# A change to a kernel

A Trainium2 kernel in Tile. Each change is traced through the code before it is run; then its result is given, and at the end why.

## The inputs

The reference program's inputs, by name, type and shape:

~~~text
x: float32 [64, 128, 128]
ctx_768: float32 [64, 77, 96]
L0_xattn_w_q: float32 [128, 1024]
L0_xattn_w_kv: float32 [96, 2048]
L0_xattn_w_out: float32 [1024, 128]
L0_xattn_b_out: float32 [128]
L0_ffn_router_w: float32 [8, 128]
L0_ffn_w1: float32 [8, 176, 128]
L0_ffn_w2: float32 [8, 128, 176]
L0_ffn_w3: float32 [8, 176, 128]
L0_ffn_sw1: float32 [176, 128]
L0_ffn_sw2: float32 [128, 176]
L0_ffn_sw3: float32 [176, 128]
~~~

## The kernel

This version passes the check below.

~~~python
from contextlib import ExitStack
import concourse.bass as bass
import concourse.tile as tile
from concourse import mybir
from concourse._compat import with_exitstack
from concourse.masks import make_identity
F32 = mybir.dt.float32
AF = mybir.ActivationFunctionType
ALU = mybir.AluOpType
AX = mybir.AxisListType
B, NQ, D = 64, 128, 128
NKV, DC = 77, 96
NH, HD = 16, 64
INNER = NH * HD
NCHUNK = INNER // 128
E, I = 8, 176
IR = I - 128
HI = 64 + IR
NPAIR = E // 2
G = 4
NG = B // G
T = G * NQ
TK = G * NKV
EPS = 1e-5
AHEAD = 2
LEAST = 2.0**-126
SCALE = HD ** -0.5
@with_exitstack
def xattn_moe_kernel(
    ctx: ExitStack,
    tc: tile.TileContext,
    x: bass.AP,
    ctxT: bass.AP,
    w_q: bass.AP,
    w_kv: bass.AP,
    w_out: bass.AP,
    b_out: bass.AP,
    rwT: bass.AP,
    w13: bass.AP,
    w2f: bass.AP,
    w2r: bass.AP,
    sw13: bass.AP,
    sw2: bass.AP,
    out: bass.AP,
):
    nc = tc.nc
    PSUM = bass.MemoryType.PSUM
    const = ctx.enter_context(tc.tile_pool(name="const", bufs=1))
    grp = ctx.enter_context(tc.tile_pool(name="grp", bufs=2))
    bat = ctx.enter_context(tc.tile_pool(name="bat", bufs=2))
    ffn = ctx.enter_context(tc.tile_pool(name="ffn", bufs=2))
    small = ctx.enter_context(tc.tile_pool(name="small", bufs=3))
    ps_s = ctx.enter_context(tc.tile_pool(name="ps_s", bufs=2, space=PSUM))
    ps_g = ctx.enter_context(tc.tile_pool(name="ps_g", bufs=4, space=PSUM))
    ident = const.tile([128, 128], F32, name="ident")
    make_identity(nc, ident)
    mhalf = const.tile([128, G], F32, name="mhalf")
    nc.gpsimd.memset(mhalf, -0.5)
    rank = const.tile([128, G, E], F32, name="rank")
    for e in range(E):
        nc.gpsimd.memset(rank[:, :, e : e + 1], float(E - e))
    wq_sb = const.tile([D, INNER], F32, name="wq_sb")
    wkv_sb = const.tile([DC, 2 * INNER], F32, name="wkv_sb")
    wo_sb = const.tile([128, NCHUNK, D], F32, name="wo_sb")
    bo_sb = const.tile([128, D], F32, name="bo_sb")
    rw_sb = const.tile([D, E], F32, name="rw_sb")
    w13_sb = const.tile([D, NPAIR, 6, 128], F32, name="w13_sb")
    w2f_sb = const.tile([128, E, D], F32, name="w2f_sb")
    w2r_sb = const.tile([HI, NPAIR, 2 * D], F32, name="w2r_sb")
    sw13_sb = const.tile([D, 2 * I], F32, name="sw13_sb")
    sw2f_sb = const.tile([128, D], F32, name="sw2f_sb")
    sw2r_sb = const.tile([IR, D], F32, name="sw2r_sb")
    def load_inputs(g):
        xg = grp.tile([128, G, D], F32, tag="xg", name=f"xg_{g}", bufs=3)
        nc.sync.dma_start(out=xg, in_=x[g * G : (g + 1) * G].rearrange("b t d -> t b d"))
        cT = grp.tile([DC, TK], F32, tag="cT", name=f"cT_{g}", bufs=3)
        nc.sync.dma_start(out=cT, in_=ctxT[:, g * TK : (g + 1) * TK])
        return xg, cT
    first = load_inputs(0)
    nc.scalar.dma_start(out=wq_sb, in_=w_q)
    nc.gpsimd.dma_start(out=wkv_sb[:, :INNER], in_=w_kv[:, :INNER])
    nc.gpsimd.dma_start(out=wkv_sb[:, INNER:], in_=w_kv[:, INNER:])
    nc.scalar.dma_start(out=wo_sb, in_=w_out.rearrange("(c p) d -> p c d", p=128))
    nc.scalar.dma_start(out=bo_sb, in_=b_out.rearrange("(o d) -> o d", o=1).broadcast_to([128, D]))
    nc.gpsimd.dma_start(out=rw_sb, in_=rwT)
    nc.gpsimd.dma_start(out=w13_sb, in_=w13)
    nc.gpsimd.dma_start(out=w2f_sb, in_=w2f)
    nc.gpsimd.dma_start(out=w2r_sb, in_=w2r)
    nc.gpsimd.dma_start(out=sw13_sb, in_=sw13)
    nc.gpsimd.dma_start(out=sw2f_sb, in_=sw2[:128])
    nc.gpsimd.dma_start(out=sw2r_sb, in_=sw2[128:])
    def bank(name, p=128):
        return ps_g.tile([128, 512], F32, tag="g", name=name)[:p]
    def layernorm_T(src, tag, name):
        st = small.tile([128, G, 6], F32, tag="st", name=f"st_{name}")
        mv = small.tile([128, G, 2], F32, tag="mv", name=f"mv_{name}")
        for b in range(G):
            nc.vector.bn_stats(st[:, b, :], src[:, b, :])
        for b in range(G):
            nc.vector.bn_aggr(mv[:, b, :], st[:, b, :])
        ve = small.tile([128, G], F32, tag="ve", name=f"ve_{name}")
        nc.vector.tensor_scalar(ve, mv[:, :, 1], EPS, None, ALU.add)
        rs = small.tile([128, G], F32, tag="rs", name=f"rs_{name}")
        nc.gpsimd.tensor_tensor(rs, ve, mhalf, ALU.pow)
        xn = grp.tile([128, G, D], F32, tag="xn", name=f"xn_{name}")
        for b in range(G):
            nc.vector.tensor_scalar(
                xn[:, b, :], src[:, b, :], mv[:, b, 0:1], rs[:, b : b + 1], ALU.subtract, ALU.mult
            )
        pt = bank(f"pxT_{name}")
        for b in range(G):
            nc.tensor.transpose(pt[:, b * 128 : (b + 1) * 128], xn[:, b, :], ident)
        xT = grp.tile([D, T], F32, tag=tag, name=f"{tag}_{name}")
        nc.scalar.copy(xT, pt)
        return xT
    def project(g, xg, cT):
        xb = grp.tile([128, G, D], F32, tag="xb", name=f"xb_{g}")
        nc.gpsimd.tensor_tensor(
            xb, xg, bo_sb.rearrange("p (o d) -> p o d", o=1).broadcast_to([128, G, D]), ALU.add
        )
        xnT = layernorm_T(xg, "xnT", f"a{g}")
        qT = grp.tile([128, NCHUNK, T], F32, tag="qT", name=f"qT_{g}")
        kT = grp.tile([128, NCHUNK, TK], F32, tag="kT", name=f"kT_{g}")
        for c in range(NCHUNK):
            cs = slice(c * 128, (c + 1) * 128)
            pq = bank(f"pq_{g}_{c}")
            nc.tensor.matmul(pq, wq_sb[:, cs], xnT, start=True, stop=True)
            nc.scalar.copy(qT[:, c, :], pq)
            pk = bank(f"pk_{g}_{c}")
            nc.tensor.matmul(pk[:, :TK], wkv_sb[:, cs], cT, start=True, stop=True)
            nc.vector.tensor_copy(kT[:, c, :], pk[:, :TK])
        return xb, qT, kT
    def over_keys(a):
        return a.rearrange("p r (j o) -> p r j o", o=1).broadcast_to([128, 2, 4, NKV])
    def attention(g, cT, xb, qT, kT):
        x1 = grp.tile([128, G, D], F32, tag="x1", name=f"x1_{g}")
        held = {}
        def scores(b, t):
            n = f"{g}_{b}_{t}"
            ts, ks = slice(b * NQ, (b + 1) * NQ), slice(b * NKV, (b + 1) * NKV)
            ps = ps_s.tile([128, 2, 512], F32, tag="s", name=f"ps_{n}")
            for j in range(4):
                c = 4 * t + j
                for r in range(2):
                    hs = slice(r * HD, (r + 1) * HD)
                    nc.tensor.matmul(
                        ps[:, r, j * NKV : (j + 1) * NKV], qT[hs, c, ts], kT[hs, c, ks], start=True, stop=True
                    )
            sc = ps[:, :, : 4 * NKV].rearrange("p r (j k) -> p r j k", k=NKV)
            mx = small.tile([128, 2, 4], F32, tag="mx", name=f"mx_{n}")
            nc.vector.tensor_reduce(mx, sc, AX.X, ALU.max)
            at = bat.tile([128, 2, 4, NKV], F32, tag="at", name=f"at_{n}", bufs=4)
            nc.vector.tensor_tensor(at, sc, over_keys(mx), ALU.subtract)
            nc.scalar.activation(at, at, AF.Exp, scale=SCALE)
            sm = small.tile([128, 2, 4], F32, tag="sm", name=f"sm_{n}")
            nc.vector.tensor_reduce(sm, at, AX.X, ALU.add)
            ri = small.tile([128, 2, 4], F32, tag="ri", name=f"ri_{n}")
            nc.vector.reciprocal(ri, sm)
            nc.gpsimd.tensor_tensor(at, at, over_keys(ri), ALU.mult)
            return at
        def values(b):
            v = bat.tile([NKV, INNER], F32, tag="v", name=f"v_{g}_{b}", bufs=3)
            for h in range(2):
                pv = bank(f"pv_{g}_{b}_{h}", NKV)
                nc.tensor.matmul(
                    pv,
                    cT[:, b * NKV : (b + 1) * NKV],
                    wkv_sb[:, INNER + h * 512 : INNER + (h + 1) * 512],
                    start=True,
                    stop=True,
                )
                nc.scalar.copy(v[:, h * 512 : (h + 1) * 512], pv)
            oT = bat.tile([128, NCHUNK, NQ], F32, tag="oT", name=f"oT_{g}_{b}", bufs=3)
            return v, oT
        def transposed(b, t, at):
            n = f"{g}_{b}_{t}"
            aT = bat.tile([NKV, 4, 2, NQ], F32, tag="aT", name=f"aT_{n}", bufs=3)
            for jj in range(2):
                pa = bank(f"pa_{n}_{jj}", NKV)
                for k in range(4):
                    nc.tensor.transpose(pa[:, k * NQ : (k + 1) * NQ], at[:, k % 2, 2 * jj + k // 2, :], ident)
                dst = aT[:, 2 * jj : 2 * jj + 2].rearrange("p j r q -> p (j r q)")
                if jj == 0:
                    nc.scalar.copy(dst, pa)
                else:
                    nc.vector.tensor_copy(dst, pa)
            return aT
        def weighted(b, t, aT):
            v, oT = held[b]
            po = bank(f"po_{g}_{b}_{t}")
            for j in range(4):
                for r in range(2):
                    h = 8 * t + 2 * j + r
                    nc.tensor.matmul(
                        po[r * HD : (r + 1) * HD, j * NQ : (j + 1) * NQ],
                        v[:, h * HD : (h + 1) * HD],
                        aT[:, j, r, :],
                        start=True,
                        stop=True,
                    )
            nc.scalar.copy(oT[:, 4 * t : 4 * t + 4, :].rearrange("p c q -> p (c q)"), po)
        def project_out(b):
            oT = held[b][1]
            py = bank(f"py_{g}_{b}")
            for c in range(NCHUNK):
                nc.tensor.matmul(py[:, :D], oT[:, c, :], wo_sb[:, c, :], start=(c == 0), stop=(c == NCHUNK - 1))
            nc.vector.tensor_tensor(x1[:, b, :], py[:, :D], xb[:, b, :], ALU.add)
        units = [(b, t) for b in range(G) for t in range(2)]
        at, aT = {}, {}
        for i in range(len(units) + AHEAD + 2):
            if i < len(units):
                b, t = units[i]
                at[i] = scores(b, t)
                if t == 0:
                    held[b] = values(b)
            k = i - AHEAD
            if 0 <= k < len(units):
                aT[k] = transposed(*units[k], at.pop(k))
            k -= 1
            if 0 <= k < len(units):
                weighted(*units[k], aT.pop(k))
            k -= 1
            if 0 <= k < len(units) and units[k][1] == 1:
                project_out(units[k][0])
        return x1
    def gates(g, x2T):
        shape = [128, G, E]
        def wide(a):
            return a.rearrange("p (b o) -> p b o", o=1).broadcast_to(shape)
        def t3(tag):
            return small.tile(shape, F32, tag=tag, name=f"{tag}_{g}", bufs=2)
        def t2(tag):
            return small.tile([128, G], F32, tag=tag, name=f"{tag}_{g}", bufs=2)
        pl = bank(f"pl_{g}")
        for b in range(G):
            nc.tensor.matmul(
                pl[:, b * E : (b + 1) * E], x2T[:, b * NQ : (b + 1) * NQ], rw_sb, start=True, stop=True
            )
        lg = t3("lg")
        nc.vector.tensor_copy(lg.rearrange("p b e -> p (b e)"), pl[:, : G * E])
        m = t2("gm")
        nc.vector.tensor_reduce(m, lg, AX.X, ALU.max)
        sc = t3("gsc")
        nc.vector.tensor_tensor(sc, lg, wide(m), ALU.subtract)
        nc.scalar.activation(sc, sc, AF.Exp)
        s = t2("gs")
        nc.vector.tensor_reduce(s, sc, AX.X, ALU.add)
        ri = t2("gri")
        nc.vector.reciprocal(ri, s)
        nc.vector.tensor_tensor(sc, sc, wide(ri), ALU.mult)
        nc.vector.scalar_tensor_tensor(sc, sc, LEAST, sc, ALU.is_ge, ALU.mult)
        def first_max(src, k):
            mk = t2(f"gm{k}")
            nc.vector.tensor_reduce(mk, src, AX.X, ALU.max)
            eq = t3(f"geq{k}")
            nc.vector.tensor_tensor(eq, src, wide(mk), ALU.is_equal)
            nc.vector.tensor_tensor(eq, eq, rank, ALU.mult)
            ik = t2(f"gi{k}")
            nc.vector.tensor_reduce(ik, eq, AX.X, ALU.max)
            nc.vector.tensor_tensor(eq, eq, wide(ik), ALU.is_equal)
            return eq
        one = first_max(sc, 1)
        rest = t3("grest")
        nc.vector.scalar_tensor_tensor(rest, one, -2.0, sc, ALU.mult, ALU.add)
        two = first_max(rest, 2)
        gate = t3("gate")
        nc.vector.tensor_tensor(gate, one, two, ALU.add)
        nc.vector.tensor_tensor(gate, gate, lg, ALU.mult)
        return gate
    def feed_forward(g, x1, x2T, gate):
        def hidden(p):
            shared = p == NPAIR
            hs = []
            for i in range(2 if shared else 3):
                if shared:
                    m = 128 if i == 0 else IR
                    l1 = sw13_sb[:, i * 128 : i * 128 + m]
                    l3 = sw13_sb[:, I + i * 128 : I + i * 128 + m]
                else:
                    m = 128 if i < 2 else HI
                    l1 = w13_sb[:, p, 2 * i, :m]
                    l3 = w13_sb[:, p, 2 * i + 1, :m]
                n = f"{g}_{p}_{i}"
                p1 = bank(f"p1_{n}", m)
                nc.tensor.matmul(p1, l1, x2T, start=True, stop=True)
                p3 = bank(f"p3_{n}", m)
                nc.tensor.matmul(p3, l3, x2T, start=True, stop=True)
                a = ffn.tile([128, T], F32, tag="a", name=f"a_{n}", bufs=3)[:m]
                nc.scalar.activation(a, p1, AF.Silu)
                h = ffn.tile([128, T], F32, tag=f"h{i}", name=f"h_{n}")[:m]
                nc.vector.tensor_tensor(h, a, p3, ALU.mult)
                hs.append(h)
            return hs
        def combined(p, hs):
            shared = p == NPAIR
            for b in range(G):
                ts = slice(b * NQ, (b + 1) * NQ)
                py = bank(f"pf_{g}_{p}_{b}")
                if shared:
                    nc.tensor.matmul(py[:, :D], hs[0][:, ts], sw2f_sb, start=True, stop=False)
                    nc.tensor.matmul(py[:, :D], hs[1][:, ts], sw2r_sb, start=False, stop=True)
                    nc.vector.tensor_tensor(x1[:, b, :], py[:, :D], x1[:, b, :], ALU.add)
                    continue
                nc.tensor.matmul(py[:, : 2 * D], hs[2][:, ts], w2r_sb[:, p, :], start=True, stop=False)
                for k in range(2):
                    nc.tensor.matmul(
                        py[:, k * D : (k + 1) * D], hs[k][:, ts], w2f_sb[:, 2 * p + k, :], start=False, stop=(k == 1)
                    )
                for k in range(2):
                    e = 2 * p + k
                    nc.vector.scalar_tensor_tensor(
                        x1[:, b, :], py[:, k * D : (k + 1) * D], gate[:, b, e : e + 1], x1[:, b, :], ALU.mult, ALU.add
                    )
        hs = hidden(0)
        for p in range(NPAIR + 1):
            ahead = hidden(p + 1) if p < NPAIR else None
            combined(p, hs)
            hs = ahead
        nc.sync.dma_start(out=out[g * G : (g + 1) * G].rearrange("b t d -> t b d"), in_=x1)
    cT = first[1]
    projected = project(0, *first)
    for g in range(NG):
        loaded = load_inputs(g + 1) if g + 1 < NG else None
        x1 = attention(g, cT, *projected)
        if loaded is not None:
            cT = loaded[1]
            projected = project(g + 1, *loaded)
        x2T = layernorm_T(x1, "x2T", f"f{g}")
        gate = gates(g, x2T)
        feed_forward(g, x1, x2T, gate)
def _laid_out(inputs):
    import numpy as np
    a = {k: np.asarray(v) for k, v in inputs.items()}
    f = np.float32
    w1, w3 = (a[f"L0_ffn_{n}"].transpose(2, 0, 1) for n in ("w1", "w3"))
    w13 = np.zeros((D, NPAIR, 6, 128), f)
    for k, w in enumerate((w1, w3)):
        for r in range(2):
            w13[:, :, 2 * r + k, :] = w[:, r::2, :128]
            w13[:, :, 4 + k, 64 * r : 64 * r + IR] = w[:, r::2, 128:]
    w2 = a["L0_ffn_w2"].transpose(2, 0, 1)
    w2r = np.zeros((HI, NPAIR, 2 * D), f)
    for r in range(2):
        w2r[64 * r : 64 * r + IR, :, r * D : (r + 1) * D] = w2[128:, r::2, :]
    return {
        "x": a["x"],
        "ctxT": a["ctx_768"].transpose(2, 0, 1).reshape(DC, B * NKV),
        "w_q": a["L0_xattn_w_q"],
        "w_kv": a["L0_xattn_w_kv"],
        "w_out": a["L0_xattn_w_out"],
        "b_out": a["L0_xattn_b_out"],
        "rwT": a["L0_ffn_router_w"].T,
        "w13": w13,
        "w2f": w2[:128],
        "w2r": w2r,
        "sw13": np.concatenate([a["L0_ffn_sw1"].T, a["L0_ffn_sw3"].T], axis=1),
        "sw2": a["L0_ffn_sw2"].T,
    }
def kernel(**inputs):
    import numpy as _np
    import concourse.bacc as _bacc
    import concourse.tile as _tile
    from concourse.bass_utils import run_bass_kernel_spmd as _run
    nc = _bacc.Bacc("TRN2", target_bir_lowering=False, num_devices=1)
    arrays, args = {}, []
    for name, v in _laid_out(inputs).items():
        v = _np.ascontiguousarray(v)
        arrays[f"in_{name}_dram"] = v
        args.append(nc.dram_tensor(f"in_{name}_dram", v.shape, mybir.dt.from_np(v.dtype), kind="ExternalInput").ap())
    out = nc.dram_tensor("out_0_dram", (B, NQ, D), F32, kind="ExternalOutput").ap()
    with _tile.TileContext(nc) as tc:
        xattn_moe_kernel(tc, *args, out)
    r = _run(nc, [arrays], core_ids=[0])
    return r.results[0]["out_0_dram"]
~~~

## The check

Each version is built for the chip and then run in the instruction-level simulator with its race detector on. The run must end, and the outputs must be finite and agree with the reference within bounds. A version can fail by a data race, a semaphore race, a deadlock, NaN or inf, wrong values, a read of memory that it has not written, or a refusal by the build. The simulator fills memory that was never written with NaN and refuses most reads of bytes that still belong to an earlier tile. Tile gives a tile its slot at its first write; tiles of one tag take their slots in the order in which the code first writes them, while other ready work may be reordered; a deadlock over slots is found when the kernel is built.

## Change 1, to the kernel above

~~~diff
--- before.py
+++ after.py
@@ -31,8 +31,9 @@
     tc: tile.TileContext,
     x: bass.AP,
     ctxT: bass.AP,
-    w_q: bass.AP,
-    w_kv: bass.AP,
+    wqT: bass.AP,
+    wkT: bass.AP,
+    w_v: bass.AP,
     w_out: bass.AP,
     b_out: bass.AP,
     rwT: bass.AP,
@@ -59,8 +60,10 @@
     rank = const.tile([128, G, E], F32, name="rank")
     for e in range(E):
         nc.gpsimd.memset(rank[:, :, e : e + 1], float(E - e))
-    wq_sb = const.tile([D, INNER], F32, name="wq_sb")
-    wkv_sb = const.tile([DC, 2 * INNER], F32, name="wkv_sb")
+    wqT_sb = const.tile([HD, NH, D], F32, name="wqT_sb")
+    wkT_sb = const.tile([HD, NH, DC], F32, name="wkT_sb")
+    wkq_sb = const.tile([DC, NH, D], F32, name="wkq_sb")
+    wv_sb = const.tile([DC, INNER], F32, name="wv_sb")
     wo_sb = const.tile([128, NCHUNK, D], F32, name="wo_sb")
     bo_sb = const.tile([128, D], F32, name="bo_sb")
     rw_sb = const.tile([D, E], F32, name="rw_sb")
@@ -77,9 +80,9 @@
         nc.sync.dma_start(out=cT, in_=ctxT[:, g * TK : (g + 1) * TK])
         return xg, cT
     first = load_inputs(0)
-    nc.scalar.dma_start(out=wq_sb, in_=w_q)
-    nc.gpsimd.dma_start(out=wkv_sb[:, :INNER], in_=w_kv[:, :INNER])
-    nc.gpsimd.dma_start(out=wkv_sb[:, INNER:], in_=w_kv[:, INNER:])
+    nc.scalar.dma_start(out=wqT_sb, in_=wqT.rearrange("(h p) d -> p h d", p=HD))
+    nc.gpsimd.dma_start(out=wkT_sb, in_=wkT.rearrange("(h p) d -> p h d", p=HD))
+    nc.gpsimd.dma_start(out=wv_sb, in_=w_v)
     nc.scalar.dma_start(out=wo_sb, in_=w_out.rearrange("(c p) d -> p c d", p=128))
     nc.scalar.dma_start(out=bo_sb, in_=b_out.rearrange("(o d) -> o d", o=1).broadcast_to([128, D]))
     nc.gpsimd.dma_start(out=rw_sb, in_=rwT)
@@ -113,39 +116,52 @@
         xT = grp.tile([D, T], F32, tag=tag, name=f"{tag}_{name}")
         nc.scalar.copy(xT, pt)
         return xT
+    def fold_weights():
+        for q in range(NH // 4):
+            pw = bank(f"pw_{q}", DC)
+            for k in range(4):
+                h = 4 * q + k
+                nc.tensor.matmul(pw[:, k * D : (k + 1) * D], wkT_sb[:, h, :], wqT_sb[:, h, :], start=True, stop=True)
+            dst = wkq_sb[:, 4 * q : 4 * q + 4, :].rearrange("p h d -> p (h d)")
+            if q % 2 == 0:
+                nc.scalar.copy(dst, pw)
+            else:
+                nc.vector.tensor_copy(dst, pw)
     def project(g, xg, cT):
         xb = grp.tile([128, G, D], F32, tag="xb", name=f"xb_{g}")
         nc.gpsimd.tensor_tensor(
             xb, xg, bo_sb.rearrange("p (o d) -> p o d", o=1).broadcast_to([128, G, D]), ALU.add
         )
-        xnT = layernorm_T(xg, "xnT", f"a{g}")
-        qT = grp.tile([128, NCHUNK, T], F32, tag="qT", name=f"qT_{g}")
-        kT = grp.tile([128, NCHUNK, TK], F32, tag="kT", name=f"kT_{g}")
-        for c in range(NCHUNK):
-            cs = slice(c * 128, (c + 1) * 128)
-            pq = bank(f"pq_{g}_{c}")
-            nc.tensor.matmul(pq, wq_sb[:, cs], xnT, start=True, stop=True)
-            nc.scalar.copy(qT[:, c, :], pq)
-            pk = bank(f"pk_{g}_{c}")
-            nc.tensor.matmul(pk[:, :TK], wkv_sb[:, cs], cT, start=True, stop=True)
-            nc.vector.tensor_copy(kT[:, c, :], pk[:, :TK])
-        return xb, qT, kT
+        kx = grp.tile([D, NH, TK], F32, tag="kx", name=f"kx_{g}")
+        xnT = None
+        for h in range(NH):
+            pk = bank(f"pk_{g}_{h}")
+            nc.tensor.matmul(pk[:, :TK], wkq_sb[:, h, :], cT, start=True, stop=True)
+            if h % 2 == 0:
+                nc.scalar.copy(kx[:, h, :], pk[:, :TK])
+            else:
+                nc.vector.tensor_copy(kx[:, h, :], pk[:, :TK])
+            if h == 7:
+                xnT = layernorm_T(xg, "xnT", f"a{g}")
+        return xb, xnT, kx
     def over_keys(a):
         return a.rearrange("p r (j o) -> p r j o", o=1).broadcast_to([128, 2, 4, NKV])
-    def attention(g, cT, xb, qT, kT):
+    def attention(g, cT, xb, xnT, kx):
         x1 = grp.tile([128, G, D], F32, tag="x1", name=f"x1_{g}")
         held = {}
         def scores(b, t):
             n = f"{g}_{b}_{t}"
             ts, ks = slice(b * NQ, (b + 1) * NQ), slice(b * NKV, (b + 1) * NKV)
             ps = ps_s.tile([128, 2, 512], F32, tag="s", name=f"ps_{n}")
-            for j in range(4):
-                c = 4 * t + j
-                for r in range(2):
-                    hs = slice(r * HD, (r + 1) * HD)
-                    nc.tensor.matmul(
-                        ps[:, r, j * NKV : (j + 1) * NKV], qT[hs, c, ts], kT[hs, c, ks], start=True, stop=True
-                    )
+            for r in range(2):
+                h = 8 * t + 4 * r
+                nc.tensor.matmul(
+                    ps[:, r, : 4 * NKV].rearrange("p (j k) -> p j k", k=NKV),
+                    xnT[:, ts],
+                    kx[:, h : h + 4, ks],
+                    start=True,
+                    stop=True,
+                )
             sc = ps[:, :, : 4 * NKV].rearrange("p r (j k) -> p r j k", k=NKV)
             mx = small.tile([128, 2, 4], F32, tag="mx", name=f"mx_{n}")
             nc.vector.tensor_reduce(mx, sc, AX.X, ALU.max)
@@ -165,7 +181,7 @@
                 nc.tensor.matmul(
                     pv,
                     cT[:, b * NKV : (b + 1) * NKV],
-                    wkv_sb[:, INNER + h * 512 : INNER + (h + 1) * 512],
+                    wv_sb[:, h * 512 : (h + 1) * 512],
                     start=True,
                     stop=True,
                 )
@@ -174,13 +190,13 @@
             return v, oT
         def transposed(b, t, at):
             n = f"{g}_{b}_{t}"
-            aT = bat.tile([NKV, 4, 2, NQ], F32, tag="aT", name=f"aT_{n}", bufs=3)
-            for jj in range(2):
-                pa = bank(f"pa_{n}_{jj}", NKV)
-                for k in range(4):
-                    nc.tensor.transpose(pa[:, k * NQ : (k + 1) * NQ], at[:, k % 2, 2 * jj + k // 2, :], ident)
-                dst = aT[:, 2 * jj : 2 * jj + 2].rearrange("p j r q -> p (j r q)")
-                if jj == 0:
+            aT = bat.tile([NKV, 8, NQ], F32, tag="aT", name=f"aT_{n}", bufs=3)
+            for r in range(2):
+                pa = bank(f"pa_{n}_{r}", NKV)
+                for j in range(4):
+                    nc.tensor.transpose(pa[:, j * NQ : (j + 1) * NQ], at[:, r, j, :], ident)
+                dst = aT[:, 4 * r : 4 * r + 4].rearrange("p h q -> p (h q)")
+                if r == 0:
                     nc.scalar.copy(dst, pa)
                 else:
                     nc.vector.tensor_copy(dst, pa)
@@ -194,7 +210,7 @@
                     nc.tensor.matmul(
                         po[r * HD : (r + 1) * HD, j * NQ : (j + 1) * NQ],
                         v[:, h * HD : (h + 1) * HD],
-                        aT[:, j, r, :],
+                        aT[:, 2 * j + r, :],
                         start=True,
                         stop=True,
                     )
@@ -317,6 +333,7 @@
             combined(p, hs)
             hs = ahead
         nc.sync.dma_start(out=out[g * G : (g + 1) * G].rearrange("b t d -> t b d"), in_=x1)
+    fold_weights()
     cT = first[1]
     projected = project(0, *first)
     for g in range(NG):
@@ -345,8 +362,9 @@
     return {
         "x": a["x"],
         "ctxT": a["ctx_768"].transpose(2, 0, 1).reshape(DC, B * NKV),
-        "w_q": a["L0_xattn_w_q"],
-        "w_kv": a["L0_xattn_w_kv"],
+        "wqT": a["L0_xattn_w_q"].T,
+        "wkT": a["L0_xattn_w_kv"][:, :INNER].T,
+        "w_v": a["L0_xattn_w_kv"][:, INNER:],
         "w_out": a["L0_xattn_w_out"],
         "b_out": a["L0_xattn_b_out"],
         "rwT": a["L0_ffn_router_w"].T,
~~~

### Trace

1. The diff, hunk by hunk.
- Signature: `w_q`, `w_kv` become `wqT`, `wkT`, `w_v`.
- Constants: `wq_sb`, `wkv_sb` leave; `wqT_sb` [64,16,128], `wkT_sb` [64,16,96], `wkq_sb` [96,16,128], `wv_sb` [96,1024] arrive.
- Loads: one scalar and two gpsimd DMAs replaced.
- `fold_weights`: four `g` banks, each with four matmuls and one copy into `wkq_sb`.
- `project`: tags `qT`, `kT` leave, `kx` [128,16,308] arrives; `layernorm_T` moves to after h = 7; `xnT` is returned.
- `scores`: eight matmuls become two with three-dimensional operands; head order changes.
- `values`: `wv_sb` indices. `transposed`/`weighted`: `aT` is [77,8,128], with new indices.
- Main body: call of `fold_weights()`. Host: three arrays laid out anew.

2. Names and argument order. The dictionary yields x, ctxT, wqT, wkT, w_v, w_out, and the signature has the same order after `tc`. The old names `wq_sb` and `wkv_sb` were read in `project` and `values` only; both hunks replace those reads. `return xb, xnT, kx` matches `attention(g, cT, xb, xnT, kx)`. No stale name remains.

3. Loads. `w_q.T` is [1024,128]; `"(h p) d -> p h d", p=HD` gives [64,16,128], equal to `wqT_sb`. `w_kv[:, :INNER].T` is [1024,96] and gives [64,16,96]. `w_v` is [96,1024]. The rearrangement is on the DRAM side, so the SBUF partition stays in dim 0. Last dims are contiguous runs of 512 and 384 bytes; 64 × 16 = 1024 descriptors a side for each weight, about 64 per engine. For `wqT_sb`, on the scalar queue, that is far below the HWDGE count limit, and `ascontiguousarray` makes the sources plain. Each tile is written whole.

4. Fold arithmetic. q = 0, k = 0: `matmul(pw[:, 0:128], wkT_sb[:, 0, :], wqT_sb[:, 0, :])` contracts 64 partitions and yields [96,128], matching `bank(..., DC)` cut to 96. Element (c,d) is the sum over p of wk[c,64h+p]·wq[d,64h+p]. q = 3, k = 3: h = 15, columns 384:512, the end of the bank. Four `start=True` matmuls share a bank: does a later one spoil an earlier? The Trainium skill's PSUM page says the flag clears bits, not data, and none of these groups adds a second matmul. The columns stand. The copy takes [96,512] into `wkq_sb[:, 12:16, :]`, contiguous, 512 elements. Heads 0 to 15 are all covered by q = 0..3.

5. `project`. h = 0: `pk[:, :308]` = `wkq_sb[:, 0, :]`ᵀ [128,96] times `cT` [96,308], giving [128 d, 308]. That is 1232 bytes, inside a bank. Even h copies by ScalarE, odd by VectorE, into disjoint `kx[:, h, :]`. After h = 7 `layernorm_T` runs once and sets `xnT`; h = 15 copies the last slice. All 16 slices are written before attention's reads, and Tile orders those by dependency. `xnT = None` never escapes because h reaches 7.

6. Can the moved layer norm tie up slots? Tag `g` has four banks; order is pw_0..pw_3, pk_0..pk_7, pxT, pk_8..pk_15. pxT needs `xn`, from `xg`, `ident`, `mhalf` and statistics: none needs pk_8 or later. pk_0..7 are released by their copies, which need only the `kx` slot. `nc.scalar.copy(xT, pt)` sits among the even copies but waits only on transposes and on its `xnT` slot. No cycle follows.

7. Longer lives: `xnT` is now read through attention g. With two slots, xnT_0 takes the first and xnT_1 the second, written in `project(1)` after attention 0. xnT_2 is written in `project(2)`, coded after attention 1, and needs xnT_0, whose last reader is in attention 0. The `kx` tag runs the same way: kx_2 waits for attention 0's score matmuls. At the end, g = 15, nothing new is loaded. `x2T` has its own tag. No wait points forward.

8. Score operands. t = 0, r = 0: h = 0, stationary `xnT[:, ts]` [128 d,128 q], moving `kx[:, 0:4, ks]` [128,4,77] with steps 308 and 1. Output `ps[:, 0, :308]` viewed [128,4,77], 308 columns, one bank. r = 1 takes heads 4..7 in the next bank of the two-bank tile. For t = 1, r = 1: heads 12..15. For b = 3, `ks` is 231:308, the end of a row, so no step leaves the tensor. The Trainium skill's SBUF page gives an operand dim 0 as partitions and further element steps, up to a 4-D pattern; these have three dims. 308 is within the 512-column limit, and both operands have equal shapes. It does not state what the builder's own check accepts, so a small doubt remains.

9. Value: the sum over d of xn[q,d]·kx[d,h,k] equals q_h·k_h exactly in algebra. The later max, exponential with `scale=SCALE`, sum and reciprocal act per (r,j), unaffected by head naming. All 308 columns read by `sc` in each r are written by that matmul. Rounding is reassociated in fp32 only; a top-2 choice among nearly tied logits could flip, which is unlikely.

10. Head remapping. `at[:, r, j, :]` is head 8t + 4r + j. `transposed` puts bank column block j of r into `aT[:, 4r + j]`, local head 4r + j. `weighted` asks h = 8t + 2j + r and reads `aT[:, 2 * j + r, :]`: j = 0, r = 1 gives head 1 and index 1; j = 3, r = 1 gives 7 and 7. Index agrees with the `v` slice. The output row block r of chunk 4t + j is still head 2c + r, as `wo_sb` expects. The hypothetical mix-up does not occur.

11. `values`: `wv_sb[:, 0:512]` and `[:, 512:1024]` correspond to columns INNER onward of `w_kv`. Correct.

12. Space per partition. Constants grow by 26624 − 12288 = 14336 bytes; `grp` falls by 2·(16384 + 9856) − 2·19712 = 13056. Net growth is 1280. Totals: const about 54832, grp 69744, bat 46720, ffn 18432, small some 3 KiB: about 189 KiB against roughly 208 usable. PSUM stays 2·2 + 4 = 8 banks. It fits.

13. Engines: no GpSimd operation touches PSUM, matmuls write PSUM only, and the copies are ScalarE and VectorE with fp32. Partition starts are 0, except the unchanged 64 in `po`.

14. Weighing: no fault was found. The riskiest new access is the strided moving operand with its three-dimensional PSUM output, closed by `kx[:, h : h + 4, ks]` matching `"p (j k) -> p j k"` in shape and bank. The forecast is a pass, with residual doubt over a builder refusal or a rounding flip in the router.

Verdict before the run: it passes the check (chance of passing: 88 in 100).

### Result

The version passed the check. It also gave the right result on a Trainium2 chip.

## Why change 1 passed

A near version failed with a data race:

~~~text
PsumBankConflict: PSUM bank conflict (core 0): PE WRITE(pw_0_121) and the earlier PE WRITE(pw_0_121) both use PSUM bank 4, partitions 0-31, and nothing orders them: the earlier instruction is PE instruction #1 and engine PE is only synchronized with PE instructions through #0. PSUM collision: two Tensor Engine matmuls from different row tiles (stationary operands at SBUF partitions 0 and 64, tiling mode 64x128) write the same PSUM bank quadrant (partitions 0-95 and 0-95) without ordering. The PE array runs different row tiles of one tiling mode concurrently; on trn2 this is NRT error 1004 (PSUM_COLLISION) at 4 or more fp32 columns per matmul and silently wrong sums at 1-2 columns.
[cut]
~~~

From that version to this one:

~~~diff
--- before.py
+++ after.py
@@ -61,6 +61,6 @@
     for e in range(E):
         nc.gpsimd.memset(rank[:, :, e : e + 1], float(E - e))
-    wqT_sb = const.tile([128, NCHUNK, D], F32, name="wqT_sb")
-    wkT_sb = const.tile([128, NCHUNK, DC], F32, name="wkT_sb")
+    wqT_sb = const.tile([HD, NH, D], F32, name="wqT_sb")
+    wkT_sb = const.tile([HD, NH, DC], F32, name="wkT_sb")
     wkq_sb = const.tile([DC, NH, D], F32, name="wkq_sb")
     wv_sb = const.tile([DC, INNER], F32, name="wv_sb")
@@ -81,6 +81,6 @@
         return xg, cT
     first = load_inputs(0)
-    nc.scalar.dma_start(out=wqT_sb, in_=wqT.rearrange("(c p) d -> p c d", p=128))
-    nc.gpsimd.dma_start(out=wkT_sb, in_=wkT.rearrange("(c p) d -> p c d", p=128))
+    nc.scalar.dma_start(out=wqT_sb, in_=wqT.rearrange("(h p) d -> p h d", p=HD))
+    nc.gpsimd.dma_start(out=wkT_sb, in_=wkT.rearrange("(h p) d -> p h d", p=HD))
     nc.gpsimd.dma_start(out=wv_sb, in_=w_v)
     nc.scalar.dma_start(out=wo_sb, in_=w_out.rearrange("(c p) d -> p c d", p=128))
@@ -122,8 +122,5 @@
             for k in range(4):
                 h = 4 * q + k
-                hs = slice((h % 2) * HD, (h % 2 + 1) * HD)
-                nc.tensor.matmul(
-                    pw[:, k * D : (k + 1) * D], wkT_sb[hs, h // 2, :], wqT_sb[hs, h // 2, :], start=True, stop=True
-                )
+                nc.tensor.matmul(pw[:, k * D : (k + 1) * D], wkT_sb[:, h, :], wqT_sb[:, h, :], start=True, stop=True)
             dst = wkq_sb[:, 4 * q : 4 * q + 4, :].rearrange("p h d -> p (h d)")
             if q % 2 == 0:
~~~

The delicate place is `fold_weights`, where four matmuls write one bank `pw`, each contracting only 64 partitions. The deciding rule is in the skill's PSUM page and in the message: matmuls from different row tiles must not write one PSUM bank at the same time, and the PE array runs row tiles concurrently.

The tile `wqT_sb = const.tile([HD, NH, D], ...)`, its partner `wkT_sb`, and the `"(h p) d -> p h d"` loads put every head on partitions 0 to 63. So `wkT_sb[:, h, :]` and `wqT_sb[:, h, :]` always start at partition 0: one row tile, in queue order.

The near version held two heads per chunk and sliced `hs = slice((h % 2) * HD, ...)`. Heads 0 and 1 therefore started at partitions 0 and 64 and both wrote `pw_0`, which is the pair of row tiles the message reports. Tile had put nothing beyond queue order between them.

The former score loop also alternated `hs` by r, but its output `ps[:, r, ...]` gave each r its own 2 KiB bank. The new score matmuls contract all 128 partitions. The near version's chip behaviour is not run; the page and the message give error 1004 at this width of 128 columns.

The trace in hindsight. The recounts agree: constants 54832 bytes, `grp` 69744, `bat` 46720, `ffn` 18432, eight PSUM banks.

The pass really rests on step 13, "Partition starts are 0", a fact stated without its rule. Step 4 asked whether matmuls sharing `pw` spoil one another, but closed only the written-bits side; concurrent row tiles were never asked about, though this is the one way the near version broke.

The result settles step 8's doubt about the builder accepting the three-dimensional operands, and step 9's about a router flip exceeding the bounds on these inputs. No step leans on omitted lines.

To carry over. When a change adds matmuls that contract 64 partitions and pack several results into one PSUM bank, check that all stationary operands start at the same partition, that each row tile has its own bank or its own quadrants, or that something beyond queue order orders the writes.
